# Masked cross-attention block followed by a top-two mixture-of-experts layer

A Trainium2 kernel in raw Bass, and a series of changes to it. Each change is traced through the code, then its result is given.

The kernel handles batches in pairs, two pairs to a group and four pairs to a body, with one peeled first body, a runtime loop and one peeled last body. The sync engine loads data, GpSimd splits the context into high and low parts and normalises probabilities, and the tensor engine makes key products, scores, probability transposes, context products and per-head sums. The scalar engine copies PSUM results out as high parts and takes exponentials, while the vector engine makes low parts, maxima, sums and layer norms. Three `rot` banks, two `score_bank`, two `pv_bank` and `acc` are reused throughout. Only counted semaphores order the engines, most waits naming a group, pair or product number.

## The inputs

The reference program's inputs, by name, type and shape:

~~~text
x: float32 [64, 64, 128]
ctx_1024: float32 [64, 64, 128]
mask_BxS2_bf1: bool [64, 64]
L0_xattn_Wq: float32 [1024, 128]
L0_xattn_Wk: float32 [1024, 128]
L0_xattn_Wv: float32 [1024, 128]
L0_xattn_Wo: float32 [128, 1024]
L0_xattn_bo: float32 [128]
L0_ffn_gate_w: float32 [16, 128]
L0_ffn_w_gate: float32 [16, 128, 64]
L0_ffn_w_up: float32 [16, 128, 64]
L0_ffn_w_down: float32 [16, 64, 128]
L0_ffn_ws_gate: float32 [128, 64]
L0_ffn_ws_up: float32 [128, 64]
L0_ffn_ws_down: float32 [64, 128]
~~~

## The kernel

This version passes the check below. Parts that the changes do not touch are left out, as marked.

~~~python
from contextlib import ExitStack
import concourse.bass as bass
from concourse import mybir
F32 = mybir.dt.float32
F32R = mybir.dt.float32r
BF16 = mybir.dt.bfloat16
ALU = mybir.AluOpType
ACT = mybir.ActivationFunctionType
AX_X = mybir.AxisListType.X
P = 128
HEADS = 16
HD = 64
SEQ = 64
EXPERTS = 16
MID = 64
TOP_SCALE = 2.5
LN_EPS = 1e-5
SATURATED = 20.0
MASKED = -1e30
def at_least(eng, sem, value):
    if isinstance(value, int) and value <= 0:
        return
    eng.wait_ge(sem, value)
def xattn_moe_kernel(nc, x, ctx_in, mask, Wq, Wk, Wv, Wo, bo, gate_w, w_gate, w_up, w_down,
                     ws_gate, ws_up, ws_down, out):
    batches = x.shape[0]
    PAIRS = batches // 2
    BODIES = PAIRS // 4
    GROUPS = PAIRS // 2
    GT = 2 * P
    BLOCKS = EXPERTS // 2 + 1
    QUADS = PAIRS // 4
    LAG = 3
    QT = 4 * P
    x_tiles = x.rearrange("(t b) s d -> (t b s) d", b=2).rearrange("(t p) d -> p t d", p=P)
    out_tiles = out.rearrange("(t b) s d -> (t b s) d", b=2).rearrange("(t p) d -> p t d", p=P)
    with ExitStack() as stack:
        def sb(name, shape, dt=F32):
            return stack.enter_context(nc.sbuf_tensor(name, shape, dt))
        def sem(name):
            return stack.enter_context(nc.semaphore(name))
        bank = [stack.enter_context(nc.psum_tensor(f"bank{i}", [P, 512], F32)) for i in range(8)]
        rot = bank[0:3]
        score_bank = bank[3:5]
        pv_bank = bank[5:7]
        acc = bank[7]
        b_bank = [pv_bank[0], pv_bank[1], acc, pv_bank[0]]
        xall = sb("xall", [P, PAIRS, P])
        keys = sb("keys", [P, 2, HEADS, GT])
        r_hi = sb("r_hi", [P, 2, HEADS, GT], F32R)
        r_lo = sb("r_lo", [P, 2, HEADS, GT], F32R)
        pt_hi = sb("pt_hi", [P, 8, P], F32R)
        pt_lo = sb("pt_lo", [P, 8, P], F32R)
# ... lines 54 to 154 left out
        mask_spread, mask_made = sem("mask_spread"), sem("mask_made")
        ctx_hi_made, ctx_lo_made = sem("ctx_hi_made"), sem("ctx_lo_made")
        ct_done, ct_hi_made, ct_lo_made = sem("ct_done"), sem("ct_hi_made"), sem("ct_lo_made")
        keys_done, keys_copied = sem("keys_done"), sem("keys_copied")
        ln_step, var_made, rstd_made = sem("ln_step"), sem("var_made"), sem("rstd_made")
        xn_made, xt_done, xt_copied = sem("xn_made"), sem("xt_done"), sem("xt_copied")
        scores_done, max_made, shifted, exp_made = sem("scores_done"), sem("max_made"), sem("shifted"), sem("exp_made")
        sum_made, inv_step, inv_made, probs_made = sem("sum_made"), sem("inv_step"), sem("inv_made"), sem("probs_made")
        pt_done, pt_hi_made, pt_lo_made = sem("pt_done"), sem("pt_hi_made"), sem("pt_lo_made")
        pv_done, r_hi_made, r_lo_made = sem("pv_done"), sem("r_hi_made"), sem("r_lo_made")
        attn_done, attn_copied, attn_turned, x2_made = sem("attn_done"), sem("attn_copied"), sem("attn_turned"), sem("x2_made")
        ffn_hi_made, ffn_lo_made = sem("ffn_hi_made"), sem("ffn_lo_made")
        gwt_done, gwt_copied = sem("gwt_done"), sem("gwt_copied")
# ... lines 168 to 178 left out
        def once(bank_):
            return bank_[:].rearrange("p (b a k) -> p b a k", a=2, k=SEQ)[:, :, 0, :]
        @block.sync
        def _(sp):
            def load_ctx(group, parity):
                for half in range(2):
                    sp.dma_start(craw[half * SEQ:(half + 1) * SEQ, parity],
                                 ctx_in[bass.ds(4 * group, 4)].rearrange("b k e -> k b e")
                                 ).then_inc(ctx_landed[parity], 16)
            sp.dma_start(wk_s, Wk.rearrange("(n p) e -> p n e", p=P)).then_inc(wk_in, 16)
            sp.dma_start(wq_s, Wq.rearrange("(n p) e -> p n e", p=P)).then_inc(wk_in, 16)
            load_ctx(0, 0)
            sp.dma_start(wo_s, Wo).then_inc(wo_in, 16)
            sp.dma_start(wv_s, Wv.rearrange("(n p) e -> p n e", p=P)).then_inc(wv_in, 16)
            load_ctx(1, 1)
            sp.dma_start(bo_col[:], bo.rearrange("(d a) -> d a", a=1)).then_inc(small_in, 16)
            sp.dma_start(gw_row[:], gate_w).then_inc(small_in, 16)
            sp.dma_start(xall[:, 4:PAIRS // 2, :], x_tiles[:, 4:PAIRS // 2, :]).then_inc(x_rest_in, 16)
            sp.wait_ge(b_done, 4)
            sp.dma_start(xall[:, PAIRS // 2:PAIRS, :], x_tiles[:, PAIRS // 2:PAIRS, :]).then_inc(x_late_in, 16)
            def body(i, last):
                for parity in range(2):
                    if last:
                        continue
                    group = 2 * i + parity
                    sp.wait_ge(ctx_lo_made, group + 1)
                    sp.wait_ge(ct_done, group + 1)
                    load_ctx(group + 2, parity)
            with sp.Fori(0, BODIES - 1) as i:
                body(i, False)
            sp.wait_ge(scores_done, 2 * (PAIRS - 2))
            sp.dma_start(wg_raw[:, 0:1024].rearrange("p (e m) -> p e m", m=MID),
                         w_gate.rearrange("e h m -> h e m")).then_inc(ffn_in, 16)
# ... lines 212 to 218 left out
            with sp.Fori(0, QUADS) as quad:
                sp.wait_ge(out_made, quad + 1)
                sp.dma_start(out_tiles[:, bass.ds(4 * quad, 4), :], out_sb).then_inc(out_stored, 16)
            sp.wait_ge(out_stored, 16 * QUADS)
        @block.gpsimd
        def _(pool):
            steps = [0]
            def step(ins):
                steps[0] += 1
                ins.then_inc(pool_step, 1)
                pool.wait_ge(pool_step, steps[0])
            step(nc.gpsimd.memset(ident[:], 0.0))
            step(nc.gpsimd.affine_select(out=ident[:], in_=ident[:], compare_op=ALU.not_equal, fill=1.0,
                                         base=0, pattern=[[-1, P]], channel_multiplier=1))
            nc.gpsimd.tensor_copy(ident_b[:], ident[:]).then_inc(consts_made, 1)
            step(nc.gpsimd.memset(tri[:], 0.0))
            for half in range(2):
                rows = tri[half * SEQ:(half + 1) * SEQ, :]
                nc.gpsimd.affine_select(out=rows, in_=rows, compare_op=ALU.is_ge, fill=MASKED, base=0,
                                        pattern=[[-1, SEQ]], channel_multiplier=1).then_inc(consts_made, 1)
            step(nc.gpsimd.memset(half_of[:], 1.0))
            step(nc.gpsimd.affine_select(out=half_of[:], in_=half_of[:], compare_op=ALU.is_ge, fill=0.0,
                                         base=0, pattern=[[1, P]], channel_multiplier=-SEQ))
            nc.gpsimd.affine_select(out=half_of[:], in_=half_of[:], compare_op=ALU.is_ge, fill=0.0,
                                    base=SEQ - 1, pattern=[[-1, P]], channel_multiplier=SEQ).then_inc(consts_made, 1)
            def split_ctx(group, parity, round_):
                at_least(pool, pv_done, 8 * (group - 1))
                pool.wait_ge(ctx_landed[parity], 32 * (round_ + 1))
                nc.gpsimd.tensor_tensor(c_hi[:, parity], craw[:, parity],
                                        zero_col[:].unsqueeze(1).to_broadcast([P, 4, P]), ALU.add
                                        ).then_inc(ctx_hi_made, 1)
                pool.wait_ge(ctx_hi_made, group + 1)
                nc.gpsimd.tensor_tensor(c_lo[:, parity], craw[:, parity], c_hi[:, parity],
                                        ALU.subtract).then_inc(ctx_lo_made, 1)
            def normalise(pair):
                pool.wait_ge(inv_made, pair + 1)
                for half in range(2):
                    heads = slice(8 * half, 8 * half + 8)
                    nc.gpsimd.tensor_tensor(probs[:, heads, :], probs[:, heads, :],
                                            inv[:, heads].unsqueeze(2).to_broadcast([P, 8, SEQ]),
                                            ALU.mult).then_inc(probs_made, 1)
            nc.gpsimd.memset(minus_half[:], -0.5).then_inc(fill_made, 1)
            nc.gpsimd.memset(zero_col[:], 0.0).then_inc(fill_made, 1)
            pool.wait_ge(fill_made, 2)
            def deviation(group):
                pool.wait_ge(var_made, group + 1)
                nc.gpsimd.tensor_tensor(rstd[:], var_eps[:], minus_half[:].to_broadcast([P, 2, 1]), ALU.pow
                                        ).then_inc(rstd_made, 1)
            def deviation2(groups):
                pool.wait_ge(var2_made, groups.stop)
                tiles = slice(2 * groups.start, 2 * groups.stop)
                nc.gpsimd.tensor_tensor(rstd2[:, tiles, :], var_eps2[:, tiles, :],
                                        minus_half[:].to_broadcast([P, 2 * len(groups), 1]), ALU.pow
                                        ).then_inc(rstd2_made, 1)
            deviation(0)
            split_ctx(0, 0, 0)
            deviation(1)
            split_ctx(1, 1, 0)
            nc.gpsimd.memset(score[:], -1.0).then_inc(fill_made, 1)
            nc.gpsimd.memset(taken[:], -1.0).then_inc(fill_made, 1)
            normalise(0)
            def body(i, last):
                for s in range(4):
                    pair, parity = 4 * i + s, s // 2
                    if s % 2 == 1 and not last:
                        deviation(2 * i + parity + 2)
                    if last and s == 1:
                        deviation2(range(0, GROUPS - 4))
                    if not (last and s == 3):
                        normalise(pair + 1)
                    if s % 2 == 1 and not last:
                        split_ctx(2 * i + parity + 2, parity, i + 1)
                    if last and s == 0:
                        spread_ones()
            def spread_ones():
                pool.wait_ge(ctx_lo_made, GROUPS)
                pool.wait_ge(ct_done, GROUPS)
                step(nc.gpsimd.memset(sel_f, 0.0))
                for first_row in (0, EXPERTS):
# ... lines 298 to 307 left out
            def weight_low(k):
                hi, lo, raw = ffn_parts[k]
                pool.wait_ge(ffn_hi_made, k + 1)
                nc.gpsimd.tensor_tensor(lo, raw, hi, ALU.subtract).then_inc(ffn_lo_made, 1)
            def x2_low(quad):
                pool.wait_ge(x2_f_made, quad + 1)
                nc.gpsimd.tensor_tensor(x2_lo[:, bass.ds(quad, 1), :].rearrange("p a t -> p (a t)"), x2_f,
                                        x2_hi[:, bass.ds(quad, 1), :].rearrange("p a t -> p (a t)"),
                                        ALU.subtract).then_inc(x2_lo_made, 1)
            def hid_low(quad, n):
                rows = P if n < BLOCKS - 1 else MID
                step_no = BLOCKS * quad + n
                pool.wait_ge(hid_hi_made, step_no + 1)
                at = place(n)
                nc.gpsimd.tensor_tensor(hid_lo[0:rows, at], hid[0:rows, at], hid_hi[0:rows, at],
                                        ALU.subtract).then_inc(hid_lo_made, 1)
            def quad_body(quad, first, last):
                for n in range(BLOCKS):
                    hid_low(quad, n)
# ... lines 327 to 339 left out
        @block.tensor
        def _(pe):
            def three(out_, a_hi, a_lo, b_hi_, b_lo_, start=True, stop=True):
                nc.tensor.matmul(out_, a_hi, b_hi_, start=start, stop=False)
                nc.tensor.matmul(out_, a_lo, b_hi_, start=False, stop=False)
                return nc.tensor.matmul(out_, a_hi, b_lo_, start=False, stop=stop)
            pe.wait_ge(consts_made, 4)
            pe.wait_ge(mask_neg_made, 1)
            for c in range(4):
                nc.tensor.matmul(bank[c][:], half_of[:],
                                 mask_neg.rearrange("b t k -> b (t k)")[:, 512 * c:512 * c + 512],
                                 start=True, stop=True).then_inc(mask_spread, 1)
            pe.wait_ge(wk_in, 32)
            for c in range(4):
                for k, h in enumerate(heads_of(c)):
                    last = nc.tensor.matmul(bank[4 + c][:, k * P:(k + 1) * P], of_head(wk_s, h),
                                            of_head(wq_s, h), start=True, stop=True)
                last.then_inc(m_done, 1)
            def turn_ctx(group, parity, round_):
                pe.wait_ge(ctx_landed[parity], 32 * (round_ + 1))
                for b in range(4):
                    last = nc.tensor.transpose(rot[1][:, b * P:(b + 1) * P], craw[:, parity, b, :], ident[:])
                last.then_inc(ct_done, 1)
            def turn_x(group, into):
                pe.wait_ge(xn_made, group + 1)
                for k in range(2):
                    last = nc.tensor.transpose(into[:, k * P:(k + 1) * P], xn[:, k, :], ident[:])
                last.then_inc(xt_done, 1)
            def project_keys(j, into):
                for a in range(2):
                    h = 2 * j + a
                    last = three(into[:, a * GT:(a + 1) * GT], m_hi[:, h, :], m_lo[:, h, :], ct_hi[:], ct_lo[:])
                last.then_inc(keys_done, 1)
            def scores(pair, s):
                parity, r = s // 2, s % 2
                group = (pair - r) // 2 if isinstance(pair, int) else None
                for half in range(2):
                    at_least(pe, shifted, 2 * (pair - 1) + half + 1)
                    seen = maskb[:, bass.ds(pair, 1), :].to_broadcast([P, 8, SEQ])
                    nc.tensor.matmul(score_bank[half][:], ident_b[:], seen, start=True, stop=False,
                                     skip_group_check=True)
                    for b in range(2):
                        col = r * P + b * SEQ
                        last = nc.tensor.matmul(score_bank[half][b * SEQ:(b + 1) * SEQ, :],
                                                xt[:, parity, col:col + SEQ],
                                                keys[:, parity, 8 * half:8 * half + 8, col:col + SEQ],
                                                start=False, stop=True, skip_group_check=True)
                    last.then_inc(scores_done, 1)
            def turn_probs(pair, v, into):
                pe.wait_ge(probs_made, 2 * pair + v + 1)
                for k in range(4):
                    src = probs[:, 8 * v + 2 * k:8 * v + 2 * k + 2, :].rearrange("p h k -> p (h k)")
                    last = nc.tensor.transpose(into[:, k * P:(k + 1) * P], src, ident[:])
                last.then_inc(pt_done, 1)
            def probs_by_ctx(pair, s, b):
                parity, r = s // 2, s % 2
                for part in range(3):
                    w = c_lo if part == 1 else c_hi
                    m = pt_lo if part == 2 else pt_hi
                    for h2 in range(2):
                        if part == 0:
                            at_least(pe, r_lo_made, 4 * pair + 2 * b + h2 - 1)
                        rows = slice(h2 * SEQ, (h2 + 1) * SEQ)
                        last = nc.tensor.matmul(pv_bank[h2][:], w[rows, parity, 2 * r + b, :],
                                                m[rows, :, b * SEQ:(b + 1) * SEQ],
                                                start=(part == 0), stop=(part == 2))
                        if part == 2:
                            last.then_inc(pv_done, 1)
            def add_heads(group, parity, heads):
                for h in heads:
                    last = three(acc[:, 0:GT], b_hi[:, h, :], b_lo[:, h, :], r_hi[:, parity, h, :],
                                 r_lo[:, parity, h, :], start=(h == 0), stop=(h == HEADS - 1))
                if heads[-1] == HEADS - 1:
                    last.then_inc(attn_done, 1)
            def turn_attn(group, into):
                pe.wait_ge(attn_copied, group + 1)
                for k in range(2):
                    last = nc.tensor.transpose(into[:, k * P:(k + 1) * P], attn_t[:, k * P:(k + 1) * P], ident[:])
                last.then_inc(attn_turned, 1)
            gate_bank, up_bank, spread_bank, misc = bank[0:2], bank[2:4], bank[4:6], bank[6]
            def turn_x2(quad, into):
                pe.wait_ge(xn2_made, quad + 1)
                for k in range(4):
                    last = nc.tensor.transpose(into[:, k * P:(k + 1) * P], xn2[:, k, :], ident[:])
                last.then_inc(x2t_done, 1)
            def logits(quad, into):
                pe.wait_ge(x2_f_made, quad + 1)
                for k in range(4):
                    last = nc.tensor.matmul(into[:, k * EXPERTS:(k + 1) * EXPERTS], x2_f[:, k * P:(k + 1) * P],
                                            gw_t[:], start=True, stop=True)
                last.then_inc(logit_done, 1)
# ... lines 431 to 448 left out
            pe.wait_ge(ct_lo_made, 1)
            for j in range(8):
                if j == 0:
                    pe.wait_ge(wot_copied, 1)
                if j == 1:
                    pe.wait_ge(xt_copied, 1)
                if j % 4 == 0:
                    pe.wait_ge(m_lo_made, j // 2 + 2)
                at_least(pe, keys_copied, j - 2)
                project_keys(j, rot[(j + 2) % 3])
            pe.wait_ge(small_in, 32)
            nc.tensor.transpose(score_bank[1][:, 0:EXPERTS], gw_row[:], ident[0:EXPERTS, 0:EXPERTS]
                                ).then_inc(gwt_done, 1)
            pe.wait_ge(keys_copied, 6)
            turn_ctx(1, 1, 0)
            pe.wait_ge(keys_copied, 8)
            pe.wait_ge(wot_copied, 2)
            pe.wait_ge(gwt_copied, 1)
            scores(0, 0)
            pe.wait_ge(ct_lo_made, 2)
            project_keys(0, rot[1])
            project_keys(1, rot[2])
            project_keys(2, rot[0])
            pe.wait_ge(keys_copied, 9)
            project_keys(3, rot[1])
            pe.wait_ge(wv_in, 16)
            for c in range(4):
                at_least(pe, b_lo_made, c - 2)
                for k, h in enumerate(heads_of(c)):
                    last = nc.tensor.matmul(b_bank[c][:, k * P:(k + 1) * P], of_head(wv_s, h),
                                            of_head(wo_t, h), start=True, stop=True)
                last.then_inc(b_done, 1)
            def body(i, first, last):
                for s in range(4):
                    pair, parity, r = 4 * i + s, s // 2, s % 2
                    group = 2 * i + parity
                    last_group = last and parity == 1
                    if not (last and s == 3):
                        if r == 0:
                            at_least(pe, keys_copied, 8 * group + 8)
                        else:
                            pe.wait_ge(xt_copied, group + 2)
                            pe.wait_ge(keys_copied, 8 * (group + 1) + 8)
                        scores(pair + 1, (s + 1) % 4)
                    at_least(pe, pt_lo_made, 2 * pair)
                    if r == 0:
                        if not last_group:
                            pe.wait_ge(keys_copied, 8 * (group + 1) + 3)
                        turn_probs(pair, 0, rot[0])
                        if not last_group:
                            pe.wait_ge(keys_copied, 8 * (group + 1) + 4)
                        turn_probs(pair, 1, rot[1])
                    else:
                        if not last_group:
                            pe.wait_ge(keys_copied, 8 * (group + 1) + 8)
                        else:
                            at_least(pe, x2_made, group - 2)
# ... lines 506 to 509 left out
                    after_first = not (first and parity == 0)
                    if after_first:
                        if r == 0:
                            pe.wait_ge(r_lo_made, 8 * group)
                            at_least(pe, attn_copied, group - 1)
                        add_heads(group - 1, 1 - parity, range(8 * r, 8 * r + 4))
                    if r == 0 and not last_group:
                        project_keys(4, rot[2])
                        pe.wait_ge(pt_lo_made, 2 * pair + 1)
                        project_keys(5, rot[0])
                    if r == 1 and not last:
                        pe.wait_ge(ct_lo_made, group + 3)
                        project_keys(0, rot[1])
                        pe.wait_ge(pt_lo_made, 2 * pair + 1)
                        project_keys(1, rot[2])
                    pe.wait_ge(pt_lo_made, 2 * pair + 2)
                    if r == 0:
                        pe.wait_ge(ctx_lo_made, group + 1)
                    if first and s == 0:
                        pe.wait_ge(b_lo_made, 4)
                    probs_by_ctx(pair, s, 0)
                    if last and s == 3:
                        turn_x2(0, rot[1])
                    if r == 0 and not last_group:
                        project_keys(6, rot[1])
                        pe.wait_ge(keys_copied, 8 * (group + 1) + 5)
                        project_keys(7, rot[2])
                        pe.wait_ge(keys_copied, 8 * (group + 1) + 6)
                        turn_x(group + 1, rot[0])
                        if not last:
                            pe.wait_ge(keys_copied, 8 * (group + 1) + 7)
                            turn_ctx(group + 2, parity, i + 1)
                    if r == 1 and not last:
                        project_keys(2, rot[0])
                        pe.wait_ge(keys_copied, 8 * (group + 2) + 1)
                        project_keys(3, rot[1])
                    if r == 1 and not first:
                        pe.wait_ge(keys_copied, 8 * (group + 2) + 2) if not last else pe.wait_ge(pt_lo_made, 2 * pair + 1)
                        turn_attn(group - 2, rot[2])
                    if after_first:
                        add_heads(group - 1, 1 - parity, range(8 * r + 4, 8 * r + 8))
                    if last and s == 3:
                        pe.wait_ge(shifted, 2 * PAIRS)
                        logits(0, score_bank[0])
                    probs_by_ctx(pair, s, 1)
            body(0, True, False)
            with pe.Fori(1, BODIES - 1) as i:
                body(i, False, False)
            body(BODIES - 1, False, True)
            pe.wait_ge(x2_f_made, 1)
            turn_attn(GROUPS - 2, rot[1])
            def rest_of_attention():
                pe.wait_ge(r_lo_made, 4 * PAIRS)
                pe.wait_ge(attn_copied, GROUPS - 1)
                add_heads(GROUPS - 1, 1, range(HEADS))
            def up(quad, n):
# ... lines 566 to 578 left out
                if isinstance(quad, int) and quad == 0 and n < 2:
                    pe.wait_ge(x2_made, GROUPS - 2) if n == 0 else pe.wait_ge(logit_made, 1)
                at_least(pe, hid_made, 8 * quad + n - 1)
                three(up_bank[q][:], wu_hi[:, n, :], wu_lo[:, n, :], hi, lo)
# ... lines 583 to 590 left out
            def down(quad, n):
# ... lines 592 to 600 left out
                if n == BLOCKS - 1:
                    last.then_inc(y_done, 1)
            def quad_body(quad, first, last):
                for n in range(BLOCKS):
                    if n == 0:
# ... lines 606 to 631 left out
            def continue_first(quad):
                pe.wait_ge(r_lo_made, 4 * PAIRS)
                turn_x2(quad + 1, misc)
                turn_attn(GROUPS - 1, acc[:, GT:2 * GT])
# ... lines 636 to 653 left out
        def _(act):
# ... lines 655 to 660 left out
            def b_high(c):
                act.wait_ge(b_done, c + 1)
                copy(four_heads(b_hi, c), by_two(b_bank[c][:])).then_inc(b_hi_made, 1)
            def ctx_t_high(group):
                act.wait_ge(ct_done, group + 1)
                copy(ct_hi[:].rearrange("p (b k) -> p b k", k=SEQ), once(rot[1])).then_inc(ct_hi_made, 1)
            def x_t(group, parity, src):
                act.wait_ge(xt_done, group + 1)
                at_least(act, scores_done, 4 * (group - 1))
                copy(xt[:, parity, :], src[:, 0:GT]).then_inc(xt_copied, 1)
# ... lines 671 to 676 left out
            def exponentials(pair, half):
                act.wait_ge(shifted, 2 * pair + half + 1)
                part = probs[:, 8 * half:8 * half + 8, :]
                nc.scalar.activation(part, part, ACT.Exp, scale=HD ** -0.5).then_inc(exp_made, 1)
# ... lines 681 to 715 left out
            def x2_high(quad, src):
                act.wait_ge(x2t_done, quad + 1)
                copy(x2_hi[:, bass.ds(quad, 1), :].rearrange("p a t -> p (a t)"), src[:]).then_inc(x2_hi_made, 1)
                copy(x2_f, src[:]).then_inc(x2_f_made, 1)
            def weight_high(k):
                hi, lo, raw = ffn_parts[k]
                act.wait_ge(ffn_in, 16 * 6)
                copy(hi, raw).then_inc(ffn_hi_made, 1)
            def body(i, first, last):
                for s in range(4):
                    pair, parity, r = 4 * i + s, s // 2, s % 2
                    group = 2 * i + parity
                    last_group = last and parity == 1
                    if r == 0 and not (first and parity == 0) and not (first and parity == 1):
                        attn_out(group - 2)
                    turned = (rot[0], rot[1]) if r == 0 else (rot[2], rot[0])
                    probs_t_high(pair, 0, turned[0])
                    probs_t_high(pair, 1, turned[1])
                    have_keys = not last_group if r == 0 else not last
                    key_args = ([(group + 1, 1 - parity, 4 + j, rot[(j + 2) % 3]) for j in range(4)] if r == 0 else
                                [(group + 2, parity, j, rot[(j + 1) % 3]) for j in range(4)])
                    for j in range(4):
                        if j == 2:
                            if last and s == 2:
                                weight_high(0)
                            if last and s == 3:
                                weight_high(1)
                            r_high(pair, s, 0)
                        if have_keys:
                            keys_out(*key_args[j])
                        if j < 2 and not (last and s == 3):
                            exponentials(pair + 1, j)
                    if r == 0 and not last_group:
                        x_t(group + 1, 1 - parity, rot[0])
                        if not last:
                            ctx_t_high(group + 2)
                    if last and s == 3:
                        x2_high(0, rot[1])
                        attn_out(GROUPS - 2)
                    r_high(pair, s, 1)
# ... lines 756 to 760 left out
            def logit_silus(quad):
                act.wait_ge(logit_made, quad + 1)
                nc.scalar.activation(logit_silu[:], logit[:], ACT.Silu).then_inc(silu_of_logit, 1)
            def route_out(quad, src):
                act.wait_ge(route_turned, quad + 1)
                copy(route_t, src[0:2 * EXPERTS, :]).then_inc(route_copied, 1)
# ... lines 767 to 783 left out
            def y_out(quad):
                act.wait_ge(y_done, quad + 1)
                copy(y_t, acc[:]).then_inc(y_copied, 1)
            def quad_body(quad, first, last):
                for n in range(BLOCKS):
                    if n == LAG and not first:
# ... lines 790 to 802 left out
                    if n == 3 and not last:
                        logit_silus(quad + 1)
            act.wait_ge(pv_done, 4 * PAIRS)
            act.wait_ge(sel_f_made, 1)
            copy(sel, sel_f).then_inc(sel_made, 1)
# ... lines 808 to 817 left out
        def _(dve):
# ... lines 819 to 823 left out
            def wait_before(sem_, value):
                dve.wait_ge(sem_, value)
                nc.vector.memset(wait_cell[:], 0.0)
            def statistics(group):
                for k in range(2):
                    tile = flat(xall[:, bass.ds(2 * group + k, 1), :])
                    last = nc.vector.bn_stats(stats[:, k, :], tile)
                last.then_inc(ln_step, 1)
                wait_before(ln_step, 2 * group + 1)
                for k in range(2):
                    last = nc.vector.bn_aggr(mean_var[:, k, :], stats[:, k, :])
                last.then_inc(ln_step, 1)
                dve.wait_ge(ln_step, 2 * group + 2)
                nc.vector.tensor_scalar(var_eps[:, 0:2, :], mean_var[:, 0:2, 1:2], LN_EPS, None, ALU.add
                                        ).then_inc(var_made, 1)
            def layer_norm(group):
                dve.wait_ge(rstd_made, group + 1)
                at_least(dve, xt_done, group)
                for k in range(2):
                    tile = flat(xall[:, bass.ds(2 * group + k, 1), :])
                    last = nc.vector.tensor_scalar(xn[:, k, :], tile, mean_var[:, k, 0:1], rstd[:, k, :],
                                                   ALU.subtract, ALU.mult)
                last.then_inc(xn_made, 1)
            def m_low(c):
                dve.wait_ge(m_hi_made, c + 1)
                sub(four_heads(m_lo, c), by_two(bank[4 + c][:]), four_heads(m_hi, c)).then_inc(m_lo_made, 1)
            def b_low(c):
                dve.wait_ge(b_hi_made, c + 1)
                sub(four_heads(b_lo, c), by_two(b_bank[c][:]), four_heads(b_hi, c)).then_inc(b_lo_made, 1)
            dve.wait_ge(consts_made, 4)
            for c in range(4):
                dve.wait_ge(mask_spread, c + 1)
                nc.vector.tensor_tensor(maskb[:, 8 * c:8 * c + 8, :],
                                        bank[c][:].rearrange("p (t k) -> p t k", k=SEQ),
                                        tri[:].unsqueeze(1).to_broadcast([P, 8, SEQ]), ALU.add
                                        ).then_inc(mask_made, 1)
            def ctx_t_low(group):
                dve.wait_ge(ct_hi_made, group + 1)
                sub(ct_lo[:].rearrange("p (b k) -> p b k", k=SEQ), once(rot[1]),
                    ct_hi[:].rearrange("p (b k) -> p b k", k=SEQ)).then_inc(ct_lo_made, 1)
            def maximum(pair, half):
                dve.wait_ge(scores_done, 2 * pair + half + 1)
                nc.vector.tensor_reduce(row_max[:, 8 * half:8 * half + 8],
                                        score_bank[half][:].rearrange("p (h k) -> p h k", k=SEQ), AX_X, ALU.max
                                        ).then_inc(max_made, 1)
            def shift(pair, half):
                heads = slice(8 * half, 8 * half + 8)
                dve.wait_ge(max_made, 2 * pair + half + 1)
                if half == 0:
                    at_least(dve, pt_done, 2 * pair)
                sub(probs[:, heads, :], score_bank[half][:].rearrange("p (h k) -> p h k", k=SEQ),
                    row_max[:, heads].unsqueeze(2).to_broadcast([P, 8, SEQ])).then_inc(shifted, 1)
            def sums(pair):
                for half in range(2):
                    heads = slice(8 * half, 8 * half + 8)
                    dve.wait_ge(exp_made, 2 * pair + half + 1)
                    nc.vector.tensor_reduce(row_sum[:, heads], probs[:, heads, :], AX_X, ALU.add
                                            ).then_inc(sum_made, 1)
                nc.vector.tensor_scalar(nan_probe[:], row_max[:], 1e9, None, ALU.mult).then_inc(inv_step, 1)
                dve.wait_ge(sum_made, 2 * pair + 2)
                nc.vector.reciprocal(inv_raw[:], row_sum[:]).then_inc(inv_step, 1)
                dve.wait_ge(inv_step, 2 * pair + 2)
                at_least(dve, probs_made, 2 * pair)
                nc.vector.scalar_tensor_tensor(inv[:], nan_probe[:], 0.0, inv_raw[:], ALU.mult, ALU.add
                                               ).then_inc(inv_made, 1)
            def probs_t_low(pair, v, src):
                dve.wait_ge(pt_hi_made, 2 * pair + v + 1)
                part = slice(4 * v, 4 * v + 4)
                sub(flat(pt_lo[:, part, :]), src[:], flat(pt_hi[:, part, :])).then_inc(pt_lo_made, 1)
            def r_low(pair, s, b):
                parity, r = s // 2, s % 2
                col = r * P + b * SEQ
                for h2 in range(2):
                    dve.wait_ge(r_hi_made, 4 * pair + 2 * b + h2 + 1)
                    pick = lambda t: t[:, parity, :, col:col + SEQ].rearrange("p (n a) q -> p n a q", a=2)[:, :, h2, :]
                    sub(pick(r_lo), pv_bank[h2][:].rearrange("p (n q) -> p n q", q=SEQ), pick(r_hi)
                        ).then_inc(r_lo_made, 1)
            def add_attn(group, src):
                dve.wait_ge(attn_turned, group + 1)
                tiles = xall[:, bass.ds(2 * group, 2), :]
                nc.vector.tensor_tensor(tiles, src[:, 0:GT].rearrange("p (t d) -> p t d", d=P), tiles, ALU.add
                                        ).then_inc(x2_made, 1)
            def statistics2(group):
                wait_before(x2_made, group + 1)
                for k in range(2):
                    last = nc.vector.bn_stats(stats2[:, k, :], flat(xall[:, bass.ds(2 * group + k, 1), :]))
                last.then_inc(ln2_step, 1)
                wait_before(ln2_step, 2 * group + 1)
                for k in range(2):
                    last = nc.vector.bn_aggr(mean_var2[:, k, :], stats2[:, k, :])
                last.then_inc(ln2_step, 1)
                dve.wait_ge(ln2_step, 2 * group + 2)
                nc.vector.tensor_copy(mean2[:, bass.ds(2 * group, 2), :], mean_var2[:, :, 0:1])
                nc.vector.tensor_scalar(var_eps2[:, bass.ds(2 * group, 2), :], mean_var2[:, :, 1:2],
                                        LN_EPS, None, ALU.add).then_inc(var2_made, 1)
            def layer_norm2(quad):
                at_least(dve, x2t_done, quad)
                for k in range(4):
                    last = nc.vector.tensor_scalar(xn2[:, k, :], flat(xall[:, bass.ds(4 * quad + k, 1), :]),
                                                   flat(mean2[:, bass.ds(4 * quad + k, 1), :]),
                                                   flat(rstd2[:, bass.ds(4 * quad + k, 1), :]),
                                                   ALU.subtract, ALU.mult)
                last.then_inc(xn2_made, 1)
# ... lines 927 to 932 left out
            m_low(2)
            m_low(3)
            statistics(1)
            layer_norm(1)
            ctx_t_low(1)
            for half in range(2):
                maximum(0, half)
                shift(0, half)
            sums(0)
            for c in range(4):
                b_low(c)
            dve.wait_ge(x_rest_in, 16)
            def body(i, first, last):
                for s in range(4):
                    pair, parity, r = 4 * i + s, s // 2, s % 2
                    group = 2 * i + parity
                    more = not (last and s == 3)
                    if more:
                        maximum(pair + 1, 0)
                        maximum(pair + 1, 1)
                    turned = (rot[0], rot[1]) if r == 0 else (rot[2], rot[0])
                    probs_t_low(pair, 0, turned[0])
                    probs_t_low(pair, 1, turned[1])
                    if last and s == 3:
                        dve.wait_ge(pt_done, 2 * PAIRS)
                        dve.wait_ge(rstd2_made, 1)
                        layer_norm2(0)
                    if more:
                        shift(pair + 1, 0)
                        shift(pair + 1, 1)
                        sums(pair + 1)
                    r_low(pair, s, 0)
                    if r == 0 and not last:
                        ctx_t_low(group + 2)
                    if r == 1 and not first:
                        add_attn(group - 2, rot[2])
                    if r == 1 and not last:
                        layer_norm(group + 2)
                    r_low(pair, s, 1)
                    if r == 0 and not last:
                        statistics(group + 2)
                    if r == 1 and not first and not (last and s == 3):
                        statistics2(group - 2)
            body(0, True, False)
            dve.wait_ge(x_late_in, 16)
            with dve.Fori(1, BODIES - 1) as i:
                body(i, False, False)
            body(BODIES - 1, False, True)
            up_bank, spread_bank, misc = bank[2:4], bank[4:6], bank[6]
            dve.wait_ge(fill_made, 4)
# ... lines 983 to 992 left out
            def pick_experts(quad):
# ... lines 994 to 1003 left out
                nc.vector.tensor_copy(taken[:, :, 0:2], best[:, :, 0:2]).then_inc(top_step, 1)
                nc.vector.tensor_tensor(best_sum[:], best[:, :, 0:1], best[:, :, 1:2], ALU.add).then_inc(top_step, 1)
            def mark_experts(quad):
                t0 = 8 * quad
# ... lines 1008 to 1011 left out
                last.then_inc(top_step, 1)
                nc.vector.tensor_scalar(best_sum[:], best_sum[:], 1e-20, None, ALU.add).then_inc(top_step, 1)
                dve.wait_ge(top_step, t0 + 6)
                nc.vector.reciprocal(best_inv[:], best_sum[:]).then_inc(top_step, 1)
# ... lines 1016 to 1018 left out
            def split_route(quad):
# ... lines 1020 to 1025 left out
                dve.wait_ge(route_step, 2 * quad + 2)
                sub(route2[:, :, EXPERTS:2 * EXPERTS], route[:], route2[:, :, 0:EXPERTS]).then_inc(route_made, 1)
            def product(quad, n):
                step_no = BLOCKS * quad + n
# ... lines 1030 to 1041 left out
            def add_experts(quad):
                dve.wait_ge(y_turned, quad + 1)
                at_least(dve, out_stored, 16 * quad)
                nc.vector.tensor_tensor(out_sb, misc[:].rearrange("p (t d) -> p t d", d=P),
                                        xall[:, bass.ds(4 * quad, 4), :], ALU.add).then_inc(out_made, 1)
            def quad_body(quad, first, last):
                for n in range(BLOCKS):
# ... lines 1049 to 1076 left out
_INS = ['x', 'ctx_1024', 'mask_BxS2_bf1', 'L0_xattn_Wq', 'L0_xattn_Wk', 'L0_xattn_Wv', 'L0_xattn_Wo', 'L0_xattn_bo',
        'L0_ffn_gate_w', 'L0_ffn_w_gate', 'L0_ffn_w_up', 'L0_ffn_w_down', 'L0_ffn_ws_gate', 'L0_ffn_ws_up',
        'L0_ffn_ws_down']
def kernel(**inputs):
# ... lines 1081 to 1086 left out
    for name in _INS:
# ... lines 1088 to 1091 left out
        args.append(nc.dram_tensor(f"in_{name}", a.shape, _mybir.dt.from_np(a.dtype), kind="ExternalInput").ap())
    shape = inputs['x'].shape
    args.append(nc.dram_tensor("out_x", tuple(shape), _mybir.dt.float32, kind="ExternalOutput").ap())
# ... lines 1095 to 1098 left out
~~~

## The check

Each version is built for the chip and then run in the instruction-level simulator with its race detector on. The run must end, and the outputs must be finite and agree with the reference within bounds. A version can fail by a data race (a PSUM bank conflict among them), a semaphore race, a deadlock, NaN or inf, wrong values, a read of memory that it has not written, or a refusal by the build. The simulator fills memory that was never written with NaN and refuses most reads of bytes that still belong to an earlier tile.

## Change 1, to the kernel above

~~~diff
--- before.py
+++ after.py
@@ -351,8 +351,8 @@
                                  start=True, stop=True).then_inc(mask_spread, 1)
             pe.wait_ge(wk_in, 32)
             for c in range(4):
-                for k, h in enumerate(heads_of(c)):
-                    last = nc.tensor.matmul(bank[4 + c][:, k * P:(k + 1) * P], of_head(wk_s, h),
+                for h in range(4 * c, 4 * c + 4):
+                    last = nc.tensor.matmul(bank[4 + c][:, (h % 4) * P:(h % 4 + 1) * P], of_head(wk_s, h),
                                             of_head(wq_s, h), start=True, stop=True)
                 last.then_inc(m_done, 1)
             def turn_ctx(group, parity, round_):
~~~

The tensor engine now forms the products of `wk_s` and `wq_s` for heads `4 * c` to `4 * c + 3` in `bank[4 + c]`, in place of `heads_of(c)`. Two things are to be checked: whether each column block of `bank[4 + c]` holds the head under which its readers store it through `four_heads`, and whether matmuls that overlap in one bank use the same row tile.

`four_heads(m_lo, c)` and `by_two(bank[4 + c][:])` are unchanged and store column block `k` under the k-th head of `heads_of(c)`. `wk_s` is loaded by `"(n p) e -> p n e"` with `p=P`, so the 64 rows of head h lie in partitions 0-63 for even h and 64-127 for odd h. The passing kernel fills one bank by four matmuls with no wait between them, so `heads_of(c)` keeps to one parity. Heads `4 * c` to `4 * c + 3` have two of each, so at least two blocks go under a wrong head. That fault shows only in the output.

The second place is met sooner. For `c` = 0, behind `pe.wait_ge(wk_in, 32)`, head 0 is stationary at partition 0 and head 1 at partition 64. Both write all 128 partitions of `bank[4]`, and nothing orders them, since only the last matmul raises `m_done`. The Trainium skill's page "PSUM — Partial Sum Buffer" says different row tiles may not access one bank at the same time and software must order them. Disjoint columns do not help, so the loop's second matmul collides with its first.

Verdict: it fails with a data race.

Result: the version failed with a data race.

~~~text
PsumBankConflict: PSUM bank conflict (core 0): PE WRITE(bank4) and the earlier PE WRITE(bank4) both use PSUM bank 4, partitions 0-31, and nothing orders them: the earlier instruction is PE instruction #5 and engine PE is only synchronized with PE instructions through #0. PSUM collision: two Tensor Engine matmuls from different row tiles (stationary operands at SBUF partitions 0 and 64, tiling mode 64x128) write the same PSUM bank quadrant (partitions 0-127 and 0-127) without ordering. The PE array runs different row tiles of one tiling mode concurrently; on trn2 this is NRT error 1004 (PSUM_COLLISION) at 4 or more fp32 columns per matmul and silently wrong sums at 1-2 columns. Order the two with a semaphore wait, or put them on different banks. (neuron-cc's scheduler fences such pairs, in a pass concourse does not run; Tile serializes the accesses to each PSUM bank.)
[cut]
~~~

## Change 2, to the kernel above

This one passes the check and is taken as given; some later changes start from it.

~~~diff
--- before.py
+++ after.py
@@ -30,6 +30,7 @@
     GT = 2 * P
     BLOCKS = EXPERTS // 2 + 1
     QUADS = PAIRS // 4
+    WARM_UP = 8
     LAG = 3
     QT = 4 * P
     x_tiles = x.rearrange("(t b) s d -> (t b s) d", b=2).rearrange("(t p) d -> p t d", p=P)
@@ -44,7 +45,7 @@
         score_bank = bank[3:5]
         pv_bank = bank[5:7]
         acc = bank[7]
-        b_bank = [pv_bank[0], pv_bank[1], acc, pv_bank[0]]
+        b_bank = [pv_bank[0], pv_bank[1], acc, rot[2]]
         xall = sb("xall", [P, PAIRS, P])
         keys = sb("keys", [P, 2, HEADS, GT])
         r_hi = sb("r_hi", [P, 2, HEADS, GT], F32R)
@@ -343,6 +344,10 @@
                 nc.tensor.matmul(out_, a_hi, b_hi_, start=start, stop=False)
                 nc.tensor.matmul(out_, a_lo, b_hi_, start=False, stop=False)
                 return nc.tensor.matmul(out_, a_hi, b_lo_, start=False, stop=stop)
+            pe.wait_ge(consts_made, 1)
+            for _ in range(WARM_UP):
+                nc.tensor.matmul(acc[:], ident_b[:], ident_b[:].unsqueeze(1).to_broadcast([P, 4, P]),
+                                 start=True, stop=True)
             pe.wait_ge(consts_made, 4)
             pe.wait_ge(mask_neg_made, 1)
             for c in range(4):
@@ -473,7 +478,8 @@
             project_keys(3, rot[1])
             pe.wait_ge(wv_in, 16)
             for c in range(4):
-                at_least(pe, b_lo_made, c - 2)
+                if c == 3:
+                    pe.wait_ge(keys_copied, 10)
                 for k, h in enumerate(heads_of(c)):
                     last = nc.tensor.matmul(b_bank[c][:, k * P:(k + 1) * P], of_head(wv_s, h),
                                             of_head(wo_t, h), start=True, stop=True)
@@ -513,6 +519,8 @@
                             pe.wait_ge(r_lo_made, 8 * group)
                             at_least(pe, attn_copied, group - 1)
                         add_heads(group - 1, 1 - parity, range(8 * r, 8 * r + 4))
+                    if first and s == 0:
+                        pe.wait_ge(b_lo_made, 4)
                     if r == 0 and not last_group:
                         project_keys(4, rot[2])
                         pe.wait_ge(pt_lo_made, 2 * pair + 1)
@@ -525,8 +533,6 @@
                     pe.wait_ge(pt_lo_made, 2 * pair + 2)
                     if r == 0:
                         pe.wait_ge(ctx_lo_made, group + 1)
-                    if first and s == 0:
-                        pe.wait_ge(b_lo_made, 4)
                     probs_by_ctx(pair, s, 0)
                     if last and s == 3:
                         turn_x2(0, rot[1])
@@ -536,9 +542,6 @@
                         project_keys(7, rot[2])
                         pe.wait_ge(keys_copied, 8 * (group + 1) + 6)
                         turn_x(group + 1, rot[0])
-                        if not last:
-                            pe.wait_ge(keys_copied, 8 * (group + 1) + 7)
-                            turn_ctx(group + 2, parity, i + 1)
                     if r == 1 and not last:
                         project_keys(2, rot[0])
                         pe.wait_ge(keys_copied, 8 * (group + 2) + 1)
@@ -548,6 +551,9 @@
                         turn_attn(group - 2, rot[2])
                     if after_first:
                         add_heads(group - 1, 1 - parity, range(8 * r + 4, 8 * r + 8))
+                    if r == 0 and not last:
+                        pe.wait_ge(keys_copied, 8 * (group + 1) + 7)
+                        turn_ctx(group + 2, parity, i + 1)
                     if last and s == 3:
                         pe.wait_ge(shifted, 2 * PAIRS)
                         logits(0, score_bank[0])
@@ -963,16 +969,15 @@
                         sums(pair + 1)
                     r_low(pair, s, 0)
                     if r == 0 and not last:
+                        statistics(group + 2)
                         ctx_t_low(group + 2)
                     if r == 1 and not first:
                         add_attn(group - 2, rot[2])
                     if r == 1 and not last:
                         layer_norm(group + 2)
-                    r_low(pair, s, 1)
-                    if r == 0 and not last:
-                        statistics(group + 2)
                     if r == 1 and not first and not (last and s == 3):
                         statistics2(group - 2)
+                    r_low(pair, s, 1)
             body(0, True, False)
             dve.wait_ge(x_late_in, 16)
             with dve.Fori(1, BODIES - 1) as i:
~~~

## Change 3, on top of change 2

~~~diff
--- before.py
+++ after.py
@@ -159,7 +159,8 @@
         keys_done, keys_copied = sem("keys_done"), sem("keys_copied")
         ln_step, var_made, rstd_made = sem("ln_step"), sem("var_made"), sem("rstd_made")
         xn_made, xt_done, xt_copied = sem("xn_made"), sem("xt_done"), sem("xt_copied")
-        scores_done, max_made, shifted, exp_made = sem("scores_done"), sem("max_made"), sem("shifted"), sem("exp_made")
+        scores_done, masked, max_made = sem("scores_done"), sem("masked"), sem("max_made")
+        shifted, exp_made = sem("shifted"), sem("exp_made")
         sum_made, inv_step, inv_made, probs_made = sem("sum_made"), sem("inv_step"), sem("inv_made"), sem("probs_made")
         pt_done, pt_hi_made, pt_lo_made = sem("pt_done"), sem("pt_hi_made"), sem("pt_lo_made")
         pv_done, r_hi_made, r_lo_made = sem("pv_done"), sem("r_hi_made"), sem("r_lo_made")
@@ -251,6 +252,13 @@
                 pool.wait_ge(ctx_hi_made, group + 1)
                 nc.gpsimd.tensor_tensor(c_lo[:, parity], craw[:, parity], c_hi[:, parity],
                                         ALU.subtract).then_inc(ctx_lo_made, 1)
+            def shift(pair):
+                for half in range(2):
+                    heads = slice(8 * half, 8 * half + 8)
+                    pool.wait_ge(max_made, 2 * pair + half + 1)
+                    nc.gpsimd.tensor_tensor(probs[:, heads, :], probs[:, heads, :],
+                                            row_max[:, heads].unsqueeze(2).to_broadcast([P, 8, SEQ]),
+                                            ALU.subtract).then_inc(shifted, 1)
             def normalise(pair):
                 pool.wait_ge(inv_made, pair + 1)
                 for half in range(2):
@@ -277,10 +285,13 @@
             split_ctx(1, 1, 0)
             nc.gpsimd.memset(score[:], -1.0).then_inc(fill_made, 1)
             nc.gpsimd.memset(taken[:], -1.0).then_inc(fill_made, 1)
+            shift(0)
             normalise(0)
             def body(i, last):
                 for s in range(4):
                     pair, parity = 4 * i + s, s // 2
+                    if not (last and s == 3):
+                        shift(pair + 1)
                     if s % 2 == 1 and not last:
                         deviation(2 * i + parity + 2)
                     if last and s == 1:
@@ -377,12 +388,8 @@
                 last.then_inc(keys_done, 1)
             def scores(pair, s):
                 parity, r = s // 2, s % 2
-                group = (pair - r) // 2 if isinstance(pair, int) else None
                 for half in range(2):
-                    at_least(pe, shifted, 2 * (pair - 1) + half + 1)
-                    seen = maskb[:, bass.ds(pair, 1), :].to_broadcast([P, 8, SEQ])
-                    nc.tensor.matmul(score_bank[half][:], ident_b[:], seen, start=True, stop=False,
-                                     skip_group_check=True)
+                    at_least(pe, masked, 2 * (pair - 1) + half + 1)
                     for b in range(2):
                         col = r * P + b * SEQ
                         last = nc.tensor.matmul(score_bank[half][b * SEQ:(b + 1) * SEQ, :],
@@ -867,18 +874,18 @@
                 dve.wait_ge(ct_hi_made, group + 1)
                 sub(ct_lo[:].rearrange("p (b k) -> p b k", k=SEQ), once(rot[1]),
                     ct_hi[:].rearrange("p (b k) -> p b k", k=SEQ)).then_inc(ct_lo_made, 1)
-            def maximum(pair, half):
+            def mask_scores(pair, half):
                 dve.wait_ge(scores_done, 2 * pair + half + 1)
-                nc.vector.tensor_reduce(row_max[:, 8 * half:8 * half + 8],
-                                        score_bank[half][:].rearrange("p (h k) -> p h k", k=SEQ), AX_X, ALU.max
-                                        ).then_inc(max_made, 1)
-            def shift(pair, half):
-                heads = slice(8 * half, 8 * half + 8)
-                dve.wait_ge(max_made, 2 * pair + half + 1)
                 if half == 0:
                     at_least(dve, pt_done, 2 * pair)
-                sub(probs[:, heads, :], score_bank[half][:].rearrange("p (h k) -> p h k", k=SEQ),
-                    row_max[:, heads].unsqueeze(2).to_broadcast([P, 8, SEQ])).then_inc(shifted, 1)
+                nc.vector.tensor_tensor(probs[:, 8 * half:8 * half + 8, :],
+                                        score_bank[half][:].rearrange("p (h k) -> p h k", k=SEQ),
+                                        maskb[:, bass.ds(pair, 1), :].to_broadcast([P, 8, SEQ]), ALU.add
+                                        ).then_inc(masked, 1)
+            def maximum(pair, half):
+                heads = slice(8 * half, 8 * half + 8)
+                dve.wait_ge(masked, 2 * pair + half + 1)
+                nc.vector.tensor_reduce(row_max[:, heads], probs[:, heads, :], AX_X, ALU.max).then_inc(max_made, 1)
             def sums(pair):
                 for half in range(2):
                     heads = slice(8 * half, 8 * half + 8)
@@ -942,8 +949,8 @@
             layer_norm(1)
             ctx_t_low(1)
             for half in range(2):
+                mask_scores(0, half)
                 maximum(0, half)
-                shift(0, half)
             sums(0)
             for c in range(4):
                 b_low(c)
@@ -953,19 +960,18 @@
                     pair, parity, r = 4 * i + s, s // 2, s % 2
                     group = 2 * i + parity
                     more = not (last and s == 3)
-                    if more:
-                        maximum(pair + 1, 0)
-                        maximum(pair + 1, 1)
                     turned = (rot[0], rot[1]) if r == 0 else (rot[2], rot[0])
-                    probs_t_low(pair, 0, turned[0])
-                    probs_t_low(pair, 1, turned[1])
+                    for half in range(2):
+                        if more:
+                            mask_scores(pair + 1, half)
+                        probs_t_low(pair, half, turned[half])
                     if last and s == 3:
                         dve.wait_ge(pt_done, 2 * PAIRS)
                         dve.wait_ge(rstd2_made, 1)
                         layer_norm2(0)
                     if more:
-                        shift(pair + 1, 0)
-                        shift(pair + 1, 1)
+                        maximum(pair + 1, 0)
+                        maximum(pair + 1, 1)
                         sums(pair + 1)
                     r_low(pair, s, 0)
                     if r == 0 and not last:
~~~

The mask is now added by `mask_scores` on the vector engine instead of by a matmul, and `shift` moves to GpSimd, in place on `probs`. Two things are to be checked: whether `masked`, `max_made` and `shifted` order every access to `probs` and `row_max`, and whether the matmuls left in `scores` start each pair in `score_bank` without the previous pair's sums.

`mask_scores` writes `probs` after `scores_done`, and its half 0 also waits for `pt_done` of `2 * pair`, when both transposes of the previous pair have read `probs`. `maximum` waits for `masked`, `shift` for `max_made` and `exponentials` for `shifted`, each at `2 * pair + half + 1`. `row_max` is rewritten only after that `pt_done`, which lies behind the previous pair's `normalise` and, on the same Pool queue, its `shift`. `scores` waits for `masked` before touching a half. The first place holds.

The deleted mask matmul was the only one in `scores` with `start=True`; the two left have `start=False`. With `b` = 0 and 1 they cover partitions 0-63 and 64-127 over all 512 columns, so pair 0 leaves every `has_written` bit set. Until `logits`, the body writes `score_bank` only through `scores`, and vector reads change no bits.

The Trainium skill's page "PSUM — Partial Sum Buffer" states that a matmul without `first_mm` adds where the bit is set. Pair 1 therefore adds to pair 0's scores, and pair p holds the sum of pairs 0 to p, on top of whatever earlier matmuls left in the bank where their bits were still set. The softmax is taken of that sum, and the output values are wrong.

Verdict: it gives wrong values.

Result: the version gave wrong values.

~~~text
output 0 (64, 64, 128): relative error 3.870e-01 (under 2e-2 is asked for); farthest at (24, 45, 52): 13.545991897583008 for -15.255952835083008
~~~

## Change 4, to the kernel above

~~~diff
--- before.py
+++ after.py
@@ -474,8 +474,8 @@
             pe.wait_ge(wv_in, 16)
             for c in range(4):
                 at_least(pe, b_lo_made, c - 2)
-                for k, h in enumerate(heads_of(c)):
-                    last = nc.tensor.matmul(b_bank[c][:, k * P:(k + 1) * P], of_head(wv_s, h),
+                for h in range(4 * c, 4 * c + 4):
+                    last = nc.tensor.matmul(b_bank[c][:, (h % 4) * P:(h % 4 + 1) * P], of_head(wv_s, h),
                                             of_head(wo_t, h), start=True, stop=True)
                 last.then_inc(b_done, 1)
             def body(i, first, last):
~~~

The tensor engine now forms the products of `wv_s` and `wo_t` for heads `4 * c` to `4 * c + 3` in `b_bank[c]`, in place of `heads_of(c)`. Two things are to be checked: whether matmuls that overlap in one bank use the same row tile, and whether `b_high` and `b_low` store each column block of `b_bank[c]` under the head computed there.

`wv_s` is loaded by `"(n p) e -> p n e"` with `p=P`, so the 64 rows of head h sit in partitions 0-63 for even h and 64-127 for odd h. The new loop takes heads 0, 1, 2, 3 for `c` = 0, all into `b_bank[0]`, which is `pv_bank[0]`, that is `bank[5]`. `at_least(pe, b_lo_made, c - 2)` returns without a wait there, and only the fourth matmul raises `b_done`.

Head 0 and head 1 are therefore stationary in different row tiles, each writes all 128 partitions of `bank[5]`, and nothing stands between them. The Trainium skill's page "PSUM — Partial Sum Buffer" says row tiles may not access one bank at once unless software orders them, and that PSUM is to be guarded by bank and quadrant, not by address. The second matmul races the first.

At the second place `b_high` and `b_low` still store through `four_heads`, block `k` under the k-th head of `heads_of(c)`. The passing kernel keeps those four heads to one parity, since it too issues them without waits. Two or more blocks would go under wrong heads, but that shows only in the output, after the collision.

Verdict: it fails with a data race.

Result: the version failed with a data race.

~~~text
PsumBankConflict: PSUM bank conflict (core 0): PE WRITE(bank5) and the earlier PE WRITE(bank5) both use PSUM bank 5, partitions 0-31, and nothing orders them: the earlier instruction is PE instruction #118 and engine PE is only synchronized with PE instructions through #99. PSUM collision: two Tensor Engine matmuls from different row tiles (stationary operands at SBUF partitions 0 and 64, tiling mode 64x128) write the same PSUM bank quadrant (partitions 0-127 and 0-127) without ordering. The PE array runs different row tiles of one tiling mode concurrently; on trn2 this is NRT error 1004 (PSUM_COLLISION) at 4 or more fp32 columns per matmul and silently wrong sums at 1-2 columns. Order the two with a semaphore wait, or put them on different banks. (neuron-cc's scheduler fences such pairs, in a pass concourse does not run; Tile serializes the accesses to each PSUM bank.)
[cut]
~~~

## Change 5, to the kernel above

~~~diff
--- before.py
+++ after.py
@@ -452,8 +452,8 @@
                     pe.wait_ge(wot_copied, 1)
                 if j == 1:
                     pe.wait_ge(xt_copied, 1)
-                if j % 4 == 0:
-                    pe.wait_ge(m_lo_made, j // 2 + 2)
+                if j % 2 == 0:
+                    pe.wait_ge(m_lo_made, j // 2 + 1)
                 at_least(pe, keys_copied, j - 2)
                 project_keys(j, rot[(j + 2) % 3])
             pe.wait_ge(small_in, 32)
~~~

The first `project_keys` loop now waits on `m_lo_made` at every even `j`, for `j // 2 + 1`, instead of at every fourth `j` for `j // 2 + 2`. Two things are to be checked: whether each count covers both heads of `m_hi` and `m_lo` that `project_keys(j)` reads, and whether `m_low` has finished with `bank[4]` to `bank[7]` before later matmuls or transposes overwrite them.

`project_keys(j)` reads heads `2 * j` and `2 * j + 1` of `m_lo`. By `"(n p) e -> p n e"` these lie in opposite partition halves of `wk_s`. One bank's four matmuls run without waits, so the passing kernel's `heads_of(c)` keeps to one half, and the two heads come from different `c`. Its counts, 2 for `j` = 0 to 3 and 4 from `j` = 4, put heads 0-7 in `c` = 0 and 1 and heads 8-15 in `c` = 2 and 3.

At `j` = 4 the new count is 3, which covers `m_low(0)` to `m_low(2)`. One of heads 8 and 9 is written by `m_low(3)`. The `ct_lo_made` of 1 waited for ahead of the loop comes from `ctx_t_low(0)`, which DVE issues before `m_low(2)`, so whatever it covers for earlier `j`, it cannot cover `m_low(3)`. PE reads that `m_lo` head while DVE may still be writing it, which is a race.

At the second place, `j` = 6 waits for 4, and the loop writes only `rot`, banks 0 to 2. The `gw_row` transpose into `score_bank[1]` and later writes to banks 4 to 7 follow, so those banks are free.

Verdict: it fails with a data race.

Result: the version failed with a data race.

~~~text
RaceCondition: Single-core race (core 0)
READ(m_lo) without proper synchronization with prior op WRITE(m_lo) which is DVE instruction #18, but this READ is only synchronized with DVE instructions through #17.
Prior Instruction I-3022 : DVE TensorTensor wait:S[m_hi_made]>=4 out=[dt.float32r@m_lo_set+1152:[[2048, 128], [256, 4], [1, 128]]] in=[dt.float32@bank7_set:[[512, 128], [1, 512]], dt.float32r@m_hi_set+1152:[[2048, 128], [256, 4], [1, 128]]] op=AluOpType.subtract  update:S[m_lo_made]++1
Current Instruction I-440 :  PE Matmult out=[dt.float32@bank0_set+256:[[512, 128], [1, 256]]] in=[dt.float32r@ct_hi_set:[[256, 128], [1, 256]], dt.float32r@m_lo_set+1152:[[2048, 128], [1, 128]]] start_tensor_calc=False stop_tensor_calc=False tile_size=(128, 128) tile_position=(0, 0) 
  Fi
~~~

## Change 6, on top of change 2

~~~diff
--- before.py
+++ after.py
@@ -542,6 +542,9 @@
                         project_keys(7, rot[2])
                         pe.wait_ge(keys_copied, 8 * (group + 1) + 6)
                         turn_x(group + 1, rot[0])
+                        if not last:
+                            pe.wait_ge(keys_copied, 8 * (group + 1) + 7)
+                            turn_ctx(group + 2, parity, i + 1)
                     if r == 1 and not last:
                         project_keys(2, rot[0])
                         pe.wait_ge(keys_copied, 8 * (group + 2) + 1)
@@ -551,12 +554,11 @@
                         turn_attn(group - 2, rot[2])
                     if after_first:
                         add_heads(group - 1, 1 - parity, range(8 * r + 4, 8 * r + 8))
-                    if r == 0 and not last:
-                        pe.wait_ge(keys_copied, 8 * (group + 1) + 7)
-                        turn_ctx(group + 2, parity, i + 1)
                     if last and s == 3:
                         pe.wait_ge(shifted, 2 * PAIRS)
                         logits(0, score_bank[0])
+                    if first and s == 0:
+                        pe.wait_ge(gwt_copied, 1)
                     probs_by_ctx(pair, s, 1)
             body(0, True, False)
             with pe.Fori(1, BODIES - 1) as i:
~~~

`turn_ctx` moves back to directly after `turn_x`, ahead of `turn_attn` and the second `add_heads`, and a wait on `gwt_copied` is added before the first pair's second `probs_by_ctx`. Two things are to be checked: whether `gwt_copied` reaches 1 without work that the tensor engine issues after that wait, and whether `rot[1]` has been read by its last users when `turn_ctx` writes it.

`gwt_done` is raised by the transpose of `gw_row` that PE issues after the first `project_keys` loop. PE already executes `pe.wait_ge(gwt_copied, 1)` just before `scores(0, 0)`, so the count is 1 before `body(0, True, False)` starts. The added wait sits under `first and s == 0`, is emitted once, and asks for the same 1. It passes at once and needs nothing that PE issues later.

At `r == 0` `rot[1]` takes `turn_probs(pair, 1, rot[1])`, then `project_keys(6, rot[1])`, then `turn_ctx`. `probs_t_low` is the transpose's last reader, and PE waits for `pt_lo_made` of `2 * pair + 2` before the first `probs_by_ctx`. `project_keys(6)` is key product `8 * (group + 1) + 7`, the exact `keys_copied` count waited for before `turn_ctx`.

Afterwards `add_heads` writes `acc`, `probs_by_ctx` writes `pv_bank`, and `turn_attn` belongs to `r == 1`. The next step's transposes use `rot[2]` and `rot[0]`. `project_keys(0, rot[1])` waits for `ct_lo_made` of `group + 3`, which `ctx_t_low(group + 2)` raises after reading `rot[1]`. DVE still issues that ahead of its second `r_low`, so no circle of waits forms.

Verdict: it passes the check.

Result: the version passed the check.
